# A change to a kernel

A Trainium2 kernel in Tile. Each change is traced through the code before it is run; then its result is given, and at the end why.

## The inputs

The reference program's inputs, by name, type and shape:

~~~text
x: float32 [8, 256, 1024]
ctx_4096: float32 [8, 256, 1024]
L0_attn_q_weight: float32 [1024, 1024]
L0_attn_q_scale: float32 [1024]
L0_attn_k_weight: float32 [256, 1024]
L0_attn_k_scale: float32 [256]
L0_attn_v_weight: float32 [256, 1024]
L0_attn_v_scale: float32 [256]
L0_attn_o_weight: float32 [1024, 1024]
L0_attn_o_scale: float32 [1024]
L0_xattn_Wq_d: float32 [1024, 128]
L0_xattn_W_qk: float32 [128, 1024]
L0_xattn_Wkv_d: float32 [1024, 64]
L0_xattn_Wv_u: float32 [64, 1024]
L0_ffn_U1: float32 [1024, 256]
L0_ffn_V1: float32 [256, 5504]
L0_ffn_U2: float32 [2752, 256]
L0_ffn_V2: float32 [256, 1024]
L0_ffn_b1: float32 [5504]
L0_ffn_b2: float32 [1024]
~~~

## The kernel

This version passes the check below.

~~~python
from contextlib import ExitStack
import numpy as np
import concourse.bass as bass
import concourse.tile as tile
from concourse import mybir
from concourse.masks import make_identity
from concourse._compat import with_exitstack
F32 = mybir.dt.float32
F32R = mybir.dt.float32r
U8 = mybir.dt.uint8
AF = mybir.ActivationFunctionType
ALU = mybir.AluOpType
AX = mybir.AxisListType
PSUM = bass.MemoryType.PSUM
P = 128
FMAX = float(np.finfo(np.float32).max)
@with_exitstack
def decoder_layer(
    ctx: ExitStack,
    tc: tile.TileContext,
    x: bass.AP,
    cx: bass.AP,
    qw: bass.AP,
    qs: bass.AP,
    kw: bass.AP,
    ks: bass.AP,
    vw: bass.AP,
    vs: bass.AP,
    ow: bass.AP,
    os_: bass.AP,
    wqd: bass.AP,
    wqk: bass.AP,
    wkvd: bass.AP,
    wvu: bass.AP,
    u1: bass.AP,
    v1: bass.AP,
    u2: bass.AP,
    v2: bass.AP,
    b1: bass.AP,
    b2: bass.AP,
    out: bass.AP,
):
    nc = tc.nc
    B, S, E = x.shape
    NT = B * S // P
    TB = S // P
    EC = E // P
    H, KVH, HD = 32, 8, 32
    KVD = KVH * HD
    XH, XD = 16, 64
    R = u1.shape[1]
    RC = R // P
    INTER = u2.shape[0]
    NF = (INTER + P - 1) // P
    FULL = INTER // P
    LAST = INTER - FULL * P
    xf = x.rearrange("b (t p) e -> (b t) p e", p=P)
    cf = cx.rearrange("b (t p) e -> (b t) p e", p=P)
    of = out.rearrange("b (t p) e -> (b t) p e", p=P)
    const = ctx.enter_context(tc.tile_pool(name="const", bufs=1, side="left"))
    stat = ctx.enter_context(tc.tile_pool(name="stat", bufs=1, side="left"))
    small = ctx.enter_context(tc.tile_pool(name="small", bufs=4, side="left"))
    dram = ctx.enter_context(tc.tile_pool(name="dram", bufs=1, space=bass.MemoryType.DRAM))
    wt = ctx.enter_context(tc.tile_pool(name="weights", bufs=1, side="right"))
    psA = ctx.enter_context(tc.tile_pool(name="psA", bufs=2, space=PSUM))
    psB = ctx.enter_context(tc.tile_pool(name="psB", bufs=1, space=PSUM))
    pss = ctx.enter_context(tc.tile_pool(name="pss", bufs=4, space=PSUM))
    pso = ctx.enter_context(tc.tile_pool(name="pso", bufs=1, space=PSUM))
    xin = ctx.enter_context(tc.tile_pool(name="x_in", bufs=4, side="left"))
    wk_ = ctx.enter_context(tc.tile_pool(name="work", bufs=1, side="left"))
    ident = const.tile([P, P], F32, name="ident")
    make_identity(nc, ident)
    ones = const.tile([P, P], F32, name="ones")
    nc.gpsimd.memset(ones, 1.0)
    mhalf = const.tile([P, TB], F32, name="mhalf")
    nc.gpsimd.memset(mhalf, -0.5)
    x1 = dram.tile([NT, P, E], F32, name="x1")
    x2 = dram.tile([NT, P, E], F32, name="x2")
    dve, act = nc.vector.tensor_copy, nc.scalar.copy
    turn = [0]
    def bank(shape, name):
        turn[0] += 1
        if turn[0] % 3 == 1:
            return psB.tile(shape, F32, tag="psB", name=name)
        return psA.tile(shape, F32, tag="psA", name=name)
    def moments(mv, j, xs):
        st = small.tile([P, 2, 6], F32, tag="st", name="st")
        for h in range(2):
            nc.vector.bn_stats(st[:, h, :], xs[:, h * 512 : (h + 1) * 512])
        nc.vector.bn_aggr(mv[:, j, :], st.rearrange("p a b -> p (a b)"))
    def inv_std(rs, mv):
        nc.gpsimd.tensor_scalar_add(rs, mv[:, :, 1], 1e-5)
        nc.gpsimd.tensor_tensor(rs, rs, mhalf[:, : rs.shape[1]], ALU.pow)
    idle, credit = [], [0.0]
    def need(st):
        while not st.ready:
            idle.pop(0)()
    def statistics(st, mv, rs, tiles, first=False):
        st.ready = False
        def piece(j, h):
            if h == 0:
                st.six = small.tile([P, 2, 6], F32, tag="st", name="st")
            nc.vector.bn_stats(st.six[:, h, :], tiles[j][:, h * 512 : (h + 1) * 512])
            if h == 1:
                nc.vector.bn_aggr(mv[:, j, :], st.six.rearrange("p a b -> p (a b)"))
                if j == TB - 1:
                    inv_std(rs, mv)
                    st.ready = True
        pieces = [lambda j=j, h=h: piece(j, h) for j in range(TB) for h in range(2)]
        idle[:] = pieces + idle if first else idle + pieces
    mv2 = [stat.tile([P, TB, 2], F32, name=f"mv2_{b}") for b in range(B)]
    rs2 = [stat.tile([P, TB], F32, name=f"rs2_{b}") for b in range(B)]
    mv3 = [stat.tile([P, TB, 2], F32, name=f"mv3_{b}") for b in range(B)]
    rs3 = [stat.tile([P, TB], F32, name=f"rs3_{b}") for b in range(B)]
    def normed_half(x_, mv, rs, h):
        xn = wk_.tile([P, 512], F32, tag="xn", name="xn", bufs=2)
        nc.vector.tensor_scalar(
            xn, x_[:, h * 512 : (h + 1) * 512], mv, rs, ALU.subtract, ALU.mult
        )
        return xn
    def four_T(src, name):
        ps = bank([P, 4, P], name)
        for k in range(4):
            nc.tensor.transpose(ps[:, k, :], src[:, k * P : (k + 1) * P], ident)
        return ps
    class State:
        pass
    later, ripe = [], []
    def settle():
        now = list(ripe)
        ripe[:] = later
        later.clear()
        for f in now:
            f()
    class Part:
        def __init__(self, us, main, ahead=None):
            self.us, self.main, self.todo = us, main, ahead
        def ahead(self):
            if self.todo is not None:
                self.todo()
                self.todo = None
    queue = []
    def run_part():
        settle()
        p = queue.pop(0)
        p.ahead()
        if queue:
            queue[0].ahead()
        p.main()
        credit[0] += p.us
        while idle and credit[0] > 1.7:
            credit[0] -= 1.7
            idle.pop(0)()
        if not idle:
            credit[0] = 0.0
    qT_w = [wt.tile([P, EC, P], F32R, tag=f"qw{c}", name=f"qT_w{c}") for c in range(EC)]
    kT_w = wt.tile([P, EC, KVD], F32R, tag="kw", name="kT_w")
    vT_w = wt.tile([P, EC, KVD], F32R, tag="vw", name="vT_w")
    oT_w = wt.tile([P, EC, E], F32R, tag="ow", name="oT_w")
    v_sc = wt.tile([P, KVD], F32, tag="v_sc", name="v_sc")
    o_sc = wt.tile([P, E], F32, tag="o_sc", name="o_sc")
    def load_x(b):
        out = []
        for t in range(TB):
            xs = xin.tile([P, E], F32, tag="xin", name="xs")
            nc.sync.dma_start(xs, xf[b * TB + t])
            out.append(xs)
        return out
    xb, xr = {}, {}
    prow = wk_.tile([20, P], F32, tag="z", name="prow", bufs=2)
    for gh in range(2):
        nc.sync.dma_start(
            prow[gh * 4 : (gh + 1) * 4, :].rearrange("r (j d) -> r j d", d=HD),
            qs[gh * 512 : (gh + 1) * 512].rearrange("(j r d) -> r j d", j=4, r=4),
        )
    nc.sync.dma_start(prow[8:10, :], ks.rearrange("(c p) -> c p", p=P))
    nc.sync.dma_start(prow[10:12, :], vs.rearrange("(c p) -> c p", p=P))
    nc.sync.dma_start(prow[12:20, :], os_.rearrange("(c p) -> c p", p=P))
    pcol = wt.tile([P, 20], F32, name="pcol")
    ps = bank([P, 20], "ps_p")
    nc.tensor.transpose(ps, prow, ident[:20, :20])
    nc.vector.tensor_copy(pcol, ps)
    scol = wt.tile([P, 20], F32, name="scol")
    blocks = []
    def block(put, t, col, w, q=False, o=False):
        a = State()
        a.put, a.t, a.col, a.rows, a.q, a.o = put, t, col, w, q, o
        blocks.append(a)
    def columns(dst, t):
        return lambda e0: dst[:, e0 : e0 + 4, t * P : (t + 1) * P]
    for t in range(2):
        block(columns(kT_w, t), t, 8 + t, kw)
    for c in range(2):
        block(columns(qT_w[c], 0), c, c, qw, q=True)
    for t in range(2):
        block(columns(vT_w, t), t, 10 + t, vw)
    for c in range(2, EC):
        block(columns(qT_w[c], 0), c, c, qw, q=True)
    for t in range(EC):
        block(columns(oT_w, t), t, 12 + t, ow, o=True)
    room = ["oh1a", "oh1b", "ol1a", "ol1b", "oh0b", "ol0b", "oh0a", "ol0a"]
    where = room + room[:6] + room[:4] + room[:2]
    after = {}
    for i in range(len(room), len(where)):
        last = max(k for k in range(i) if where[k] == where[i])
        after.setdefault(last, []).append(i)
    def weight_load(i):
        a = blocks[i]
        a.w = wk_.tile([P, E], F32, tag=where[i], name="w")
        if a.q:
            gh, r = a.t // 4, a.t % 4
            for j in range(4):
                r0 = ((gh * 4 + j) * 4 + r) * HD
                nc.sync.dma_start(a.w[j * HD : (j + 1) * HD, :], a.rows[r0 : r0 + HD, :])
        elif a.o:
            rows = a.rows[a.t * P : (a.t + 1) * P, :]
            for c in range(EC):
                nc.sync.dma_start(
                    a.w[:, c * P : (c + 1) * P].rearrange("p (j d) -> p j d", d=HD),
                    rows.rearrange("p (g j r d) -> p g r j d", g=2, j=4, r=4)[:, c // 4, c % 4],
                )
        else:
            nc.sync.dma_start(a.w, a.rows[a.t * P : (a.t + 1) * P, :])
    def weight_sum(i):
        a = blocks[i]
        total = small.tile([P, 1], F32, tag="rs", name="total")
        nc.vector.tensor_reduce(total, a.w, AX.X, ALU.add, apply_absolute_value=True)
        s = small.tile([P, 1], F32, tag="s", name="s")
        nc.vector.tensor_scalar(s, total, 1.0 / E, 1e-8, ALU.mult, ALU.max)
        nc.gpsimd.tensor_scalar_mul(total, total, 0.0)
        nc.gpsimd.tensor_add(s, s, total)
        nc.gpsimd.tensor_mul(scol[:, a.col : a.col + 1], s, pcol[:, a.col : a.col + 1])
    def weight_turn(i):
        a = blocks[i]
        for h in range(2):
            nc.scalar.activation(
                a.put(4 * h), four_T(a.w[:, h * 512 : (h + 1) * 512], "ps_w"), AF.Sign
            )
    def weight_next(i):
        weight_turn(i)
        weight_sum(i)
        for k in after.get(i, []):
            weight_load(k)
    def scale_part(col0, n, dst):
        box = {}
        def ahead():
            box["dg"] = wk_.tile([P, n, P], F32, tag="xn", name="dg", bufs=2)
            for k in range(n):
                nc.gpsimd.tensor_scalar_mul(
                    box["dg"][:, k, :], ident, scol[:, col0 + k : col0 + k + 1]
                )
        def main():
            ps = bank([P, n, P], "ps_d")
            for k in range(n):
                nc.tensor.matmul(ps[:, k, :], ones, box["dg"][:, k, :], start=True, stop=True)
            nc.vector.tensor_copy(dst, ps.rearrange("p k c -> p (k c)"))
        return Part(0.3 * n, main, ahead)
    def weight(i):
        return Part(1.1, lambda: weight_next(i))
    def split(hi, lo, src):
        nc.scalar.copy(hi, src)
        nc.vector.tensor_sub(lo, src, hi)
    def nan_to_num(dst, y, shape, then):
        fin = wk_.tile(shape, U8, tag="fin", name="fin", bufs=2)
        tmp = wk_.tile(shape, F32, tag="z", name="tmp", bufs=2)
        nc.vector.tensor_scalar(dst, y, 0.0, 1e6, ALU.max, ALU.min)
        nc.gpsimd.tensor_scalar(tmp, y, 0.0, -1e6, ALU.min, ALU.max)
        nc.gpsimd.tensor_add(dst, dst, tmp)
        nc.vector.tensor_scalar(fin, y, 0.0, 0.0, ALU.mult, ALU.is_equal)
        def finish():
            nc.vector.copy_predicated(dst, fin, y)
            if then is not None:
                then()
        later.append(finish)
    def ln_parts(st, b):
        def ahead(q):
            t, h = q // 2, q % 2
            need(st)
            st.xn = getattr(st, "xn", {})
            st.xn[q] = normed_half(xb[b][t], st.mv[:, t, 0:1], st.rs[:, t : t + 1], h)
        def main(q):
            t, h = q // 2, q % 2
            if q == 0:
                st.xh = wk_.tile([P, EC, S], F32R, tag="xh", name="xh")
                st.xl = wk_.tile([P, EC, S], F32R, tag="xl", name="xl")
            ps = four_T(st.xn.pop(q), "ps_t")
            e4, t4 = slice(h * 4, (h + 1) * 4), slice(t * P, (t + 1) * P)
            split(st.xh[:, e4, t4], st.xl[:, e4, t4], ps)
        return [Part(0.5, lambda q=q: main(q), lambda q=q: ahead(q)) for q in range(2 * TB)]
    def ln_moments(st, b):
        st.mv = small.tile([P, TB, 2], F32, tag="mv1", name="mv1")
        st.rs = small.tile([P, TB], F32, tag="rs1", name="rs1")
        statistics(st, st.mv, st.rs, xb[b], first=True)
    def proj_T(st, w, col0, dst, then=None):
        box = {}
        def main(i):
            if i == 0:
                box["ps"] = bank([P, 2, S], "ps_q")
                box["y"] = wk_.tile([P, 2, S], F32, tag="y", name="y", bufs=2)
            ps, y = box["ps"], box["y"]
            for e in range(EC):
                for x_ in (st.xh, st.xl):
                    nc.tensor.matmul(
                        ps[:, i, :],
                        w(i, e),
                        x_[:, e, :],
                        start=(e == 0 and x_ is st.xh),
                        stop=(e == EC - 1 and x_ is st.xl),
                    )
            if i == 1:
                for k in range(2):
                    nc.scalar.activation(
                        y[:, k, :], ps[:, k, :], AF.Copy,
                        scale=scol[:, col0 + k : col0 + k + 1],
                    )
                nan_to_num(dst(), y, [P, 2, S], then)
        return [Part(2.0, lambda i=i: main(i)) for i in range(2)]
    def first_chunk(st, w, col, dst, scale=None):
        ps = bank([P, S], "ps_q1")
        for e in range(EC):
            for x_ in (st.xh, st.xl):
                nc.tensor.matmul(
                    ps, w(e), x_[:, e, :],
                    start=(e == 0 and x_ is st.xh),
                    stop=(e == EC - 1 and x_ is st.xl),
                )
        y = wk_.tile([P, S], F32, tag="y", name="y1", bufs=2)
        nc.scalar.activation(y, ps, AF.Copy, scale=scol[:, col : col + 1])
        fin = wk_.tile([P, S], U8, tag="fin", name="fin", bufs=2)
        tmp = wk_.tile([P, S], F32, tag="z", name="tmp", bufs=2)
        nc.vector.tensor_scalar(dst, y, 0.0, 1e6, ALU.max, ALU.min)
        nc.vector.tensor_scalar(tmp, y, 0.0, -1e6, ALU.min, ALU.max)
        nc.vector.tensor_scalar(fin, y, 0.0, 0.0, ALU.mult, ALU.is_equal)
        nc.vector.tensor_add(dst, dst, tmp)
        nc.vector.copy_predicated(dst, fin, y)
        if scale is not None:
            nc.vector.tensor_scalar_mul(dst, dst, scale)
    def q_parts(st, c0):
        return proj_T(
            st, lambda i, e: qT_w[c0 + i][:, e, :], c0, lambda: st.qT[:, c0 : c0 + 2, :]
        )
    K_SCALE = float(1.0 / np.sqrt(np.float32(HD)))
    def k_parts(st):
        def dst():
            st.kT = wk_.tile([P, 2, S], F32, tag="kT", name="kT", bufs=2)
            st.qT = wk_.tile([P, EC, S], F32, tag="qT", name="qT", bufs=2)
            return st.kT
        def then():
            nc.vector.tensor_scalar_mul(st.kT, st.kT, K_SCALE)
        return proj_T(st, lambda i, e: kT_w[:, e, i * P : (i + 1) * P], 8, dst, then)
    def v_parts(st):
        box = {}
        def main(t):
            if t == 0:
                box["ps"] = bank([P, TB, KVD], "ps_v")
                box["y"] = wk_.tile([P, TB, KVD], F32, tag="y", name="y", bufs=2)
            ps, y = box["ps"], box["y"]
            for e in range(EC):
                for x_ in (st.xh, st.xl):
                    nc.tensor.matmul(
                        ps[:, t, :],
                        x_[:, e, t * P : (t + 1) * P],
                        vT_w[:, e, :],
                        start=(e == 0 and x_ is st.xh),
                        stop=(e == EC - 1 and x_ is st.xl),
                    )
            if t == TB - 1:
                for k in range(TB):
                    nc.vector.tensor_mul(y[:, k, :], ps[:, k, :], v_sc)
                st.v = wk_.tile([P, TB, KVD], F32, tag="v", name="v", bufs=2)
                nan_to_num(st.v, y, [P, TB, KVD], None)
        return [Part(2.0, lambda t=t: main(t)) for t in range(TB)]
    def o_parts(st, t, h):
        b = st.b
        g = b * TB + t
        box = {}
        def main(half):
            if half == 0:
                box["ps"] = bank([P, 512], "ps_o")
            ps = box["ps"]
            for c in range(half * EC // 2, (half + 1) * EC // 2):
                for o_ in (st.oh, st.ol):
                    nc.tensor.matmul(
                        ps,
                        o_[c // 4][:, c % 4, t * P : (t + 1) * P],
                        oT_w[:, c, h * 512 : (h + 1) * 512],
                        start=(c == 0 and o_ is st.oh),
                        stop=(c == EC - 1 and o_ is st.ol),
                    )
            if half:
                y = wk_.tile([P, 512], F32, tag="y", name="y", bufs=2)
                nc.vector.tensor_mul(y, ps, o_sc[:, h * 512 : (h + 1) * 512])
                z = wk_.tile([P, 512], F32, tag="z", name="z", bufs=2)
                def then():
                    xs = xr[b][t][:, h * 512 : (h + 1) * 512]
                    nc.gpsimd.tensor_add(xs, xs, z)
                    if h == 1:
                        later.append(leave)
                def leave():
                    nc.gpsimd.dma_start(x1[g], xr[b][t])
                    if t == TB - 1:
                        statistics(xts[b], mv2[b], rs2[b], xr[b])
                nan_to_num(z, y, [P, 512], then)
        return [Part(2.0, lambda i=i: main(i)) for i in range(2)]
    def turned(p):
        ps = bank([P, TB, S], "ps_pt")
        for k in range(TB):
            for t in range(TB):
                nc.tensor.transpose(
                    ps[:, k, t * P : (t + 1) * P], p[:, t, k * P : (k + 1) * P], ident
                )
        pT = wk_.tile([P, TB, S], F32, tag="pT", name="pT", bufs=4)
        nc.scalar.copy(pT, ps)
        return pT
    class Self:
        def __init__(self, st, c):
            self.st, self.c = st, c
        def scores(self):
            st, c = self.st, self.c
            s = [pss.tile([P, TB, S], F32, tag="pss", name="s") for _ in range(4)]
            for t in range(TB):
                for j in range(4):
                    p0 = 32 * j
                    nc.tensor.matmul(
                        s[j][:, t, :],
                        st.qT[p0 : p0 + 32, c, t * P : (t + 1) * P],
                        st.kT[p0 : p0 + 32, c // 4, :],
                        start=True,
                        stop=True,
                    )
            return s
        def sums(self):
            self.po = pso.tile([P, 2, S], F32, tag="pso", name="po")
            for t in range(TB):
                nc.tensor.transpose(
                    self.po[:4, 1, t * P : (t + 1) * P], self.sm[:, t, :], ident
                )
            self.rT = wk_.tile([4, S], F32, tag="rT", name="rT")
            nc.vector.tensor_copy(self.rT, self.po[:4, 1, :])
        def spread(self):
            self.rb = wk_.tile([P, S], F32, tag="rb", name="rb")
            nc.scalar.dma_start(
                self.rb,
                self.rT.unsqueeze(1).to_broadcast([4, HD, S]),
            )
        def weighted(self, pTs):
            for k in range(TB):
                for j in range(4):
                    g, p0 = 4 * (self.c // 4) + j, 32 * j
                    nc.tensor.matmul(
                        self.po[p0 : p0 + 32, 0, :],
                        self.st.v[:, k, g * HD : (g + 1) * HD],
                        pTs[j][:, k, :],
                        start=(k == 0),
                        stop=(k == TB - 1),
                    )
        def early(self):
            pass
        def late(self):
            st, c = self.st, self.c
            if c == 0:
                i = st.b % 2
                st.oh, st.ol = [
                    [wk_.tile([P, 4, S], F32R, tag=f"{n}{i}{h}", name=n) for h in "ab"]
                    for n in ("oh", "ol")
                ]
            nc.vector.tensor_mul(self.rb, self.po[:, 0, :], self.rb)
            split(st.oh[c // 4][:, c % 4, :], st.ol[c // 4][:, c % 4, :], self.rb)
    class Cross:
        def __init__(self, st, c):
            self.st, self.c = st, c
        def scores(self):
            st, c = self.st, self.c
            s = [pss.tile([P, TB, S], F32, tag="pss", name="s") for _ in range(4)]
            for i in range(2):
                for t in range(TB):
                    for j in range(2):
                        p0 = XD * j
                        nc.tensor.matmul(
                            s[2 * i + j][:, t, :],
                            st.cqk[p0 : p0 + XD, 2 * c + i, t * P : (t + 1) * P],
                            st.ckv[p0 : p0 + XD, :],
                            start=True,
                            stop=True,
                        )
            return s
        def sums(self):
            pass
        def spread(self):
            pass
        def weighted(self, pTs):
            self.po = pso.tile([P, 2, S], F32, tag="pso", name="po")
            for i in range(2):
                for k in range(TB):
                    for j in range(2):
                        nc.tensor.matmul(
                            self.po[XD * j : XD * (j + 1), i, :],
                            self.st.ckvT[:, k, :],
                            pTs[2 * i + j][:, k, :],
                            start=(k == 0),
                            stop=(k == TB - 1),
                        )
        def early(self):
            self.ol = wk_.tile([P, 2, S], F32, tag=("oh0a", "oh0b")[self.c % 2], name="ol")
            nc.vector.tensor_copy(self.ol, self.po)
        def late(self):
            ps = bank([P, TB, 4 * XD], "ps_o")
            for t in range(TB):
                for i in range(2):
                    nc.tensor.matmul(
                        ps[:, t, i * P : (i + 1) * P],
                        self.ol[:, i, t * P : (t + 1) * P],
                        xw.wvu[:, 2 * self.c + i, :],
                        start=True,
                        stop=True,
                    )
            y = wk_.tile([P, TB, 4 * XD], F32, tag="y", name="y", bufs=2)
            nc.vector.tensor_mul(
                y.rearrange("p t (h d) -> p (t h) d", h=4),
                ps.rearrange("p t (h d) -> p (t h) d", h=4),
                self.sm.rearrange("p t h -> p (t h)").unsqueeze(2).to_broadcast([P, 4 * TB, XD]),
            )
            for t in range(TB):
                xs = self.st.x[t][:, self.c * 4 * XD : (self.c + 1) * 4 * XD]
                nc.gpsimd.tensor_add(xs, xs, y[:, t, :])
    def step(cur, prev, parts, extra=None):
        s = cur.scores()
        nm = small.tile([P, 4, TB], F32, tag="nm", name="nm")
        cur.sm = small.tile([P, TB, 4], F32, tag="sm", name="sm")
        due = prev.prev if prev is not None else None
        if due is not None:
            due.early()
        pTs = []
        for j in range(4):
            nc.vector.tensor_reduce(nm[:, j, :], s[j], AX.X, ALU.max, negate=True)
            if prev is not None:
                pTs.append(turned(prev.p[j]))
        for p in queue[: min(parts, 2)]:
            p.ahead()
        if due is not None:
            due.late()
        cur.p, cur.prev = [], prev
        exps = []
        def exp(j, t):
            if t == 0:
                cur.p.append(wk_.tile([P, TB, S], F32, tag="p", name="p", bufs=4))
            nc.scalar.activation(
                cur.p[j][:, t, :], s[j][:, t, :], AF.Exp,
                bias=nm[:, j, t : t + 1], accum_out=cur.sm[:, t, j : j + 1],
            )
        exps = [(j, t) for j in range(4) for t in range(TB)]
        pe, sc = 0.0, 1.0
        for k in range(parts):
            pe += queue[0].us
            while exps and sc < pe:
                exp(*exps.pop(0))
                sc += 0.49
            if k and k == parts - 1 and prev is not None:
                prev.spread()
            run_part()
            if k == 0 and prev is not None:
                prev.sums()
            if k == 0 and extra is not None:
                extra()
        for e in exps:
            exp(*e)
        if parts < 2 and prev is not None:
            if not parts:
                prev.sums()
            prev.spread()
        if not parts and extra is not None:
            extra()
        nc.vector.reciprocal(cur.sm, cur.sm)
        if prev is not None:
            prev.weighted(pTs)
            prev.prev = None
        return cur
    xw = State()
    xs_of = {}
    def cross_weights():
        w = wt.tile([P, 2, E], F32, tag="kw", name="w_down")
        xw.wqd = w[:, 0, :].rearrange("p (e l) -> p e l", e=EC)
        xw.wkvd = w[:, 1, :].rearrange("p (e a l) -> p e a l", e=EC, a=2)
        w = wt.tile([P, 2, E], F32, tag="vw", name="w_up")
        xw.wqk = w[:, 0, :]
        xw.wvu = w[:, 1, :].rearrange("p (i c) -> p i c", i=EC)
        nc.gpsimd.memset(w[:, 1, :], 0.0)
        nc.sync.dma_start(xw.wqd, wqd.rearrange("(e p) l -> p e l", p=P))
        nc.sync.dma_start(xw.wqk, wqk)
        for i in range(2):
            nc.sync.dma_start(xw.wkvd[:, :, i, :], wkvd.rearrange("(e p) l -> p e l", p=P))
        for j in range(2):
            nc.sync.dma_start(
                xw.wvu[XD * j : XD * (j + 1), :, XD * j : XD * (j + 1)],
                wvu.rearrange("l (i j d) -> l i j d", j=2, d=XD)[:, :, j, :],
            )
    def cross_x(st):
        st.x = []
        if st.b >= 3:
            need(fbs[(st.b - 3) // 2].half[(st.b - 3) % 2])
        for t in range(TB):
            xs = wt.tile([P, E], F32, tag=f"qw{2 * (st.b % 3) + t}", name="x1t")
            nc.sync.dma_start(xs, x1[st.b * TB + t])
            st.x.append(xs)
    def cross_c(st):
        st.c = []
        for t in range(TB):
            c = wt.tile([P, E], F32, tag=f"qw{6 + t}", name="c")
            nc.sync.dma_start(c, cf[st.b * TB + t])
            st.c.append(c)
    def ctx_parts(st, copies):
        def main(q):
            t, h = q // 2, q % 2
            if q == 0:
                st.cT = wk_.tile([P, EC, S], F32, tag="xh", name="cT")
            ps = four_T(st.c[t][:, h * 512 : (h + 1) * 512], "ps_c")
            copies[h](st.cT[:, h * 4 : (h + 1) * 4, t * P : (t + 1) * P], ps)
        return [Part(0.5, lambda q=q: main(q)) for q in range(2 * TB)]
    def ckv_part(st):
        def main():
            ps = bank([P, S], "ps_k")
            for e in range(EC):
                nc.tensor.matmul(
                    ps,
                    xw.wkvd[:, e].rearrange("p a l -> p (a l)"),
                    st.cT[:, e, :],
                    start=(e == 0),
                    stop=(e == EC - 1),
                )
            both = wk_.tile([P, 2, S], F32, tag="kT", name="ckv", bufs=2)
            st.ckv = both[:, 0, :]
            st.ckvT = both[:, 1, 0:P].rearrange("p (k l) -> p k l", k=TB)
            nc.vector.tensor_copy(st.ckv, ps)
        return [Part(3.5, main)]
    def ckvT_part(st):
        def main():
            ps = bank([P, TB, XD], "ps_kt")
            for k in range(TB):
                nc.tensor.transpose(
                    ps[:, k, :], st.ckv[0:XD, k * P : (k + 1) * P], ident[0:XD, 0:XD]
                )
            nc.vector.tensor_copy(st.ckvT, ps)
        return [Part(0.3, main)]
    def lnx_parts(st):
        def ahead(q):
            t, h = q // 2, q % 2
            need(st)
            st.xn = getattr(st, "xn", {})
            st.xn[q] = normed_half(st.x[t], mv2[st.b][:, t, 0:1], rs2[st.b][:, t : t + 1], h)
        def main(q):
            t, h = q // 2, q % 2
            if q == 0:
                st.xT = wk_.tile([P, EC, S], F32, tag="xl", name="xT")
            ps = four_T(st.xn.pop(q), "ps_t")
            dve(st.xT[:, h * 4 : (h + 1) * 4, t * P : (t + 1) * P], ps)
        return [Part(0.5, lambda q=q: main(q), lambda q=q: ahead(q)) for q in range(2 * TB)]
    def cq_part(st):
        def main():
            ps = bank([P, S], "ps_q")
            for e in range(EC):
                nc.tensor.matmul(
                    ps, xw.wqd[:, e, :], st.xT[:, e, :], start=(e == 0), stop=(e == EC - 1)
                )
            st.cq = wk_.tile([P, S], F32, tag="v", name="cq", bufs=2)
            nc.vector.tensor_scalar_mul(st.cq, ps, 1.0 / 8.0)
        return [Part(3.5, main)]
    def cqk_parts(st, copies):
        def main(i):
            if i == 0:
                st.cqk = wk_.tile([P, EC, S], F32, tag="qT", name="cqk", bufs=2)
            ps = bank([P, 2, S], "ps_qk")
            for k in range(2):
                c = 2 * i + k
                nc.tensor.matmul(
                    ps[:, k, :], xw.wqk[:, c * P : (c + 1) * P], st.cq, start=True, stop=True
                )
            copies[i % 2](st.cqk[:, 2 * i : 2 * i + 2, :], ps)
        return [Part(0.9, lambda i=i: main(i)) for i in range(EC // 2)]
    def x_leave(st):
        for t in range(TB):
            nc.gpsimd.dma_start(x2[st.b * TB + t], st.x[t])
        statistics(fbs[st.b // 2].half[st.b % 2], mv3[st.b], rs3[st.b], st.x)
    BT = 2 * TB
    W = BT * P
    NB = NT // BT
    fw = State()
    def v1_of(r, i, f, n):
        if r == 0:
            return fw.v1a[:, i * INTER + f * P : i * INTER + f * P + n]
        return fw.v1b[i][f // 8][:, (f % 8) * P : (f % 8) * P + n]
    def ffn_load_a():
        w = wt.tile([P, EC * E], F32, tag="ow", name="w_ffn")
        fw.v1a = w[:, 0 : 2 * INTER]
        fw.u1 = w[:, 2 * INTER : 2 * INTER + EC * R].rearrange("p (e r) -> p e r", e=EC)
        nc.sync.dma_start(fw.u1, u1.rearrange("(e p) r -> p e r", p=P))
        nc.sync.dma_start(fw.v1a, v1[0:P, :])
        fw.b2 = wt.tile([P, E], F32, tag="o_sc", name="b2_sb")
        nc.sync.dma_start(fw.b2, b2.partition_broadcast(P))
    def ffn_load_b():
        tags = ["oh1a", "oh1b", "ol1a", "ol1b", "ol0a", "ol0b"]
        fw.v1b = []
        for i in range(2):
            row = []
            for k in range(3):
                n = min(1024, INTER - k * 1024)
                w = wk_.tile([P, 1024], F32, tag=tags[i * 3 + k], name="v1b")
                c0 = i * INTER + k * 1024
                nc.sync.dma_start(w[:, 0:n], v1[P : 2 * P, c0 : c0 + n])
                row.append(w)
            fw.v1b.append(row)
    def ffn_bias_load():
        fw.b1_row = wk_.tile([2 * NF, P], F32, tag="rT", name="b1_row")
        nc.gpsimd.memset(fw.b1_row, 0.0)
        for i in range(2):
            nc.sync.dma_start(
                fw.b1_row[i * NF : i * NF + FULL, :],
                b1[i * INTER : i * INTER + FULL * P].rearrange("(c p) -> c p", p=P),
            )
            if LAST:
                nc.sync.dma_start(
                    fw.b1_row[i * NF + FULL : i * NF + FULL + 1, 0:LAST],
                    b1[i * INTER + FULL * P : (i + 1) * INTER].unsqueeze(0),
                )
    def ffn_bias():
        ps = bank([P, 2 * NF], "ps_b")
        nc.tensor.transpose(ps, fw.b1_row, ident[: 2 * NF, : 2 * NF])
        fw.b1 = wt.tile([P, 2 * NF], F32, tag="v_sc", name="b1_col")
        nc.vector.tensor_copy(fw.b1, ps)
    fw.u2 = []
    def u2_load(k, tile):
        w = tile.rearrange("p (f r) -> p f r", r=R)
        f0 = 4 * k
        n = min(4, FULL - f0)
        nc.sync.dma_start(
            w[:, 0:n, :], u2[f0 * P : (f0 + n) * P, :].rearrange("(f p) r -> p f r", p=P)
        )
        if LAST and f0 + n == FULL and n < 4:
            nc.sync.dma_start(w[0:LAST, n, :], u2[FULL * P : INTER, :])
        fw.u2.append(w)
    def ffn_load_u2():
        for k in range(4):
            u2_load(k, xin.tile([P, E], F32, tag="xin", name="u2_sb"))
    def ffn_load_end():
        for k in range(4, (NF + 3) // 4):
            u2_load(k, wk_.tile([P, E], F32, tag=("oh0a", "oh0b")[k - 4], name="u2_sb"))
    def ffn_load_v2():
        fw.v2 = wt.tile([P, RC, E], F32, tag="kw", name="v2_sb")
        for r in range(RC):
            nc.sync.dma_start(fw.v2[:, r, :], v2[r * P : (r + 1) * P, :])
    fbs = []
    for i in range(NB):
        fb = State()
        fb.i = i
        fb.half = [State(), State()]
        fbs.append(fb)
    def ffn_x(fb):
        while idle:
            idle.pop(0)()
        fb.x = []
        for j in range(BT):
            xs = wt.tile([P, E], F32, tag=f"qw{4 * ((fb.i + 1) % 2) + j}", name="x2t")
            nc.sync.dma_start(xs, x2[fb.i * BT + j])
            fb.x.append(xs)
    def head_parts(fb):
        def ahead(q):
            j, h = q // 2, q % 2
            b = fb.i * 2 + j // TB
            need(fb.half[j // TB])
            fb.xn = getattr(fb, "xn", {})
            fb.xn[q] = normed_half(
                fb.x[j], mv3[b][:, j % TB, 0:1], rs3[b][:, j % TB : j % TB + 1], h
            )
        def main(q):
            j, h = q // 2, q % 2
            if q == 0:
                fb.xT = [
                    wk_.tile([P, 4, W], F32, tag="qT", name="xT0", bufs=2),
                    wk_.tile([P, 4, W], F32, tag="xl", name="xT1"),
                ]
            ps = psA.tile([P, 4, P], F32, tag="psA", name="ps_t")
            xn = fb.xn.pop(q)
            for k in range(4):
                nc.tensor.transpose(ps[:, k, :], xn[:, k * P : (k + 1) * P], ident)
            (dve if h else act)(fb.xT[h][:, :, j * P : (j + 1) * P], ps)
        def factor(r):
            if r == 0:
                if fb.i % 2 == 0:
                    fb.pT = wk_.tile([P, RC, W], F32, tag="xh", name="pT")
                else:
                    fb.pT = fw.late[:, 0:RC, :]
            ps = psA.tile([P, W], F32, tag="psA", name="ps_p")
            for e in range(EC):
                nc.tensor.matmul(
                    ps,
                    fw.u1[:, e, r * P : (r + 1) * P],
                    fb.xT[e // 4][:, e % 4, :],
                    start=(e == 0),
                    stop=(e == EC - 1),
                )
            (dve if r else act)(fb.pT[:, r, :], ps)
        return [Part(0.5, lambda q=q: main(q), lambda q=q: ahead(q)) for q in range(2 * BT)] + [
            Part(7.0, lambda r=r: factor(r)) for r in range(RC)
        ]
    def hidden(fb, f):
        n = P if f < FULL else LAST
        hs = []
        for i in range(2):
            ps = pss.tile([P, W], F32, tag="pss", name="ps_h")
            for r in range(RC):
                nc.tensor.matmul(
                    ps[:n],
                    v1_of(r, i, f, n),
                    fb.pT[:, r, :],
                    start=(r == 0),
                    stop=(r == RC - 1),
                )
            hs.append(ps)
        bg = fw.b1[:n, f : f + 1]
        bu = fw.b1[:n, NF + f : NF + f + 1]
        sg = wk_.tile([P, W], F32, tag="p", name="sg", bufs=4)
        nc.scalar.activation(sg[:n], hs[0][:n], AF.Sigmoid, bias=bg)
        nc.vector.scalar_tensor_tensor(sg[:n], hs[0][:n], bg, sg[:n], ALU.add, ALU.mult)
        ac = wk_.tile([P, W], F32, tag="pT", name="ac", bufs=4)
        nc.vector.scalar_tensor_tensor(ac[:n], hs[1][:n], bu, sg[:n], ALU.add, ALU.mult)
        return ac, n
    def down(fb, f, ac, n):
        if f == 0:
            fb.zs = [
                pso.tile([P, W], F32, tag="pso", name="ps_z0"),
                psB.tile([P, W], F32, tag="psB", name="ps_z1"),
            ]
        for r in range(RC):
            nc.tensor.matmul(
                fb.zs[r],
                fw.u2[f // 4][:n, f % 4, r * P : (r + 1) * P],
                ac[:n],
                start=(f == 0),
                stop=(f == NF - 1),
            )
        if f == NF - 1:
            fb.zT = fw.late[:, RC : 2 * RC, :]
            for r, copy in enumerate((dve, act)):
                copy(fb.zT[:, r, :], fb.zs[r])
    def tail(fb, j):
        for h in range(E // 512):
            ps = psA.tile([P, 512], F32, tag="psA", name="ps_o")
            for r in range(RC):
                nc.tensor.matmul(
                    ps,
                    fb.zT[:, r, j * P : (j + 1) * P],
                    fw.v2[:, r, h * 512 : (h + 1) * 512],
                    start=(r == 0),
                    stop=(r == RC - 1),
                )
            y = wk_.tile([P, 512], F32, tag="y", name="y", bufs=2)
            nc.vector.tensor_add(y, ps, fw.b2[:, h * 512 : (h + 1) * 512])
            xs = fb.x[j][:, h * 512 : (h + 1) * 512]
            nc.gpsimd.tensor_add(xs, xs, y)
        nc.sync.dma_start(of[fb.i * BT + j], fb.x[j])
    sts, xts = [], []
    for b in range(B):
        for l in (sts, xts):
            st = State()
            st.b = b
            l.append(st)
    def mixed(a, b):
        out = []
        for i in range(max(len(a), len(b))):
            out += a[i : i + 1] + b[i : i + 1]
        return out
    def o_all(st):
        return [o_parts(st, t, h) for t in range(TB) for h in range(2)]
    def self_plan(b):
        st = sts[b]
        if b == 0:
            nxt = sts[1]
            v0 = v_parts(st)
            ln, k, v = ln_parts(nxt, 1), k_parts(nxt), v_parts(nxt)
            return [
                [weight(4), weight(5), v0[0], scale_part(10, 2, v_sc)]
                + [weight(6), v0[1], weight(7)],
                mixed(q_parts(st, 2) + q_parts(st, 4), [weight(8), weight(9), weight(10)]),
                mixed(q_parts(st, 6), [weight(11), weight(12)]),
                ln[:2] + [weight(13)] + ln[2:],
                mixed(k, [weight(14), weight(15)]),
                mixed(v, [weight(16), weight(17)]),
                mixed(q_parts(nxt, 0), [weight(18), scale_part(12, 4, o_sc[:, 0:512])])
                + [weight(19)],
                mixed(q_parts(nxt, 2), [scale_part(16, 4, o_sc[:, 512:1024])]),
            ]
        o = o_all(sts[b - 1])
        if b + 1 < B:
            nxt = sts[b + 1]
            ln = ln_parts(nxt, b + 1)
            return [
                q_parts(st, 4) + q_parts(st, 6),
                mixed(o[0], ln[:2]),
                mixed(o[1], ln[2:]),
                k_parts(nxt),
                o[2] + v_parts(nxt),
                o[3],
                q_parts(nxt, 0),
                q_parts(nxt, 2),
            ]
        x0 = xts[0]
        ln = lnx_parts(x0)
        return [
            q_parts(st, 4) + q_parts(st, 6),
            o[0],
            o[1],
            mixed(o[2], ln[:2]),
            mixed(o[3], ln[2:]),
            ctx_parts(x0, (dve, act)) + ckv_part(x0),
            cq_part(x0) + ckvT_part(x0),
            cqk_parts(x0, (dve, act)),
        ]
    o7 = []
    def cross_plan(b):
        if b + 1 == B:
            hp = head_parts(fbs[0])
            return [hp[0:4], hp[4:8], hp[8:9], hp[9:10]]
        x_ = xts[b + 1]
        o = o_all(sts[B - 1]) if b == 0 else o7
        o7[:] = o
        c, ln = ctx_parts(x_, (dve, act)), lnx_parts(x_)
        k, q, t, u = ckv_part(x_), cq_part(x_), ckvT_part(x_), cqk_parts(x_, (dve, act))
        if b == 0:
            return [c + k, mixed(o[0], ln[:2]), ln[2:] + q, t + u + o[1]]
        return [c + ln[:2], k + ln[2:], q + (o[b + 1] if b < 3 else []), t + u]
    def self_extra(b, c):
        if b == 0 and c == 1:
            return lambda: ln_moments(sts[1], 1)
        if b + 2 < B and c == EC - 1:
            return lambda: ln_moments(sts[b + 2], b + 2)
    def cross_extra(b, c):
        if c == 2 and b:
            return lambda: x_leave(xts[b - 1])
        if b == 4 and c == 1:
            return ffn_bias
    def self_loads(b, c):
        if c == 0 and b and b - 1 not in xr:
            xr[b - 1] = load_x(b - 1)
        if c == 4 and b + 2 < B:
            xb[b + 2] = load_x(b + 2)
        if b == B - 2 and c == 6:
            cross_weights()
        if b == B - 1:
            if c == 1:
                cross_x(xts[0])
                cross_c(xts[0])
            if c == 2:
                cross_x(xts[1])
                xr[b] = load_x(b)
    def cross_loads(b, c):
        if c == 1 and b + 2 < B:
            cross_c(xts[b + 2])
        if c == 3 and b + 2 < B:
            cross_x(xts[b + 2])
        if c == 0:
            if b == 0:
                cross_c(xts[1])
            if b == 2:
                ffn_load_a()
            if b == 3:
                ffn_load_b()
                ffn_bias_load()
            if b == 4:
                ffn_load_u2()
        if b == B - 2 and c == 3:
            ffn_x(fbs[0])
            ffn_load_v2()
    with tc.manual_schedule(
        engines={
            mybir.EngineType.PE,
            mybir.EngineType.DVE,
            mybir.EngineType.Activation,
            mybir.EngineType.Pool,
            mybir.EngineType.SP,
        }
    ):
        st = sts[0]
        xb[0] = load_x(0)
        for i in range(len(room)):
            weight_load(i)
        ln_moments(st, 0)
        need(st)
        weight_turn(0)
        st.xh = wk_.tile([P, EC, S], F32R, tag="xh", name="xh")
        st.xl = wk_.tile([P, EC, S], F32R, tag="xl", name="xl")
        lo = []
        for q in range(2 * TB):
            t, h = q // 2, q % 2
            xn = wk_.tile([P, 512], F32, tag="p", name="xn0", bufs=4)
            nc.vector.tensor_scalar(
                xn, xb[0][t][:, h * 512 : (h + 1) * 512],
                st.mv[:, t, 0:1], st.rs[:, t : t + 1], ALU.subtract, ALU.mult,
            )
            ps = pss.tile([P, 4, P], F32, tag="pss", name="ps_t")
            for k in range(4):
                nc.tensor.transpose(ps[:, k, :], xn[:, k * P : (k + 1) * P], ident)
            e4, t4 = slice(h * 4, (h + 1) * 4), slice(t * P, (t + 1) * P)
            nc.scalar.copy(st.xh[:, e4, t4], ps)
            lo.append((st.xl[:, e4, t4], ps, st.xh[:, e4, t4]))
        for a in lo:
            nc.vector.tensor_sub(*a)
        weight_turn(1)
        for i in range(2):
            weight_sum(i)
        for i in range(2):
            for k in after.get(i, []):
                weight_load(k)
        st.kT = wk_.tile([P, 2, S], F32, tag="kT", name="kT", bufs=2)
        st.qT = wk_.tile([P, EC, S], F32, tag="qT", name="qT", bufs=2)
        for i in range(2):
            first_chunk(
                st, lambda e: kT_w[:, e, i * P : (i + 1) * P], 8 + i, st.kT[:, i, :], K_SCALE
            )
            weight_next(2 + i)
        for i in range(2):
            first_chunk(st, lambda e: qT_w[i][:, e, :], i, st.qT[:, i, :])
        xb[1] = load_x(1)
        prev = None
        for kind, sts_, plan, loads, extra, n in (
            (Self, sts, self_plan, self_loads, self_extra, EC),
            (Cross, xts, cross_plan, cross_loads, cross_extra, XH // 4),
        ):
            for b in range(B):
                ps_ = plan(b)
                for p in ps_:
                    queue.extend(p)
                for c in range(n):
                    loads(b, c)
                    prev = step(kind(sts_[b], c), prev, len(ps_[c]), extra(b, c))
        pairs = [(fb, f) for fb in fbs for f in range(NF)]
        acs = {}
        def hidden_next(n):
            acs[n] = hidden(*pairs[n])
        prev.prev.early()
        pTs = [turned(p) for p in prev.p]
        prev.prev.late()
        fw.late = None
        hidden_next(0)
        prev.weighted(pTs)
        hidden_next(1)
        prev.early()
        prev.late()
        ffn_load_end()
        fw.late = wt.tile([P, 2 * RC, W], F32, tag="vw", name="late")
        settle()
        settle()
        lag = 2
        for n in range(2, len(pairs) + lag):
            fb, f = pairs[n] if n < len(pairs) else (None, n)
            if fb is not None:
                hidden_next(n)
                if fb.i == 0 and f == 3:
                    x_leave(xts[B - 1])
                elif idle:
                    idle.pop(0)()
                if fb.i + 1 < NB:
                    if f == 6:
                        ffn_x(fbs[fb.i + 1])
                    if f == 8:
                        hp = head_parts(fbs[fb.i + 1])
                        queue.extend(hp)
                        queue[0].ahead()
                    if 9 <= f < 9 + len(hp):
                        run_part()
            m = n - lag
            down(*pairs[m], *acs.pop(m))
            if fb is not None and fb.i and 2 <= f < 2 + BT:
                tail(fbs[fb.i - 1], f - 2)
        for j in range(BT):
            tail(fbs[NB - 1], j)
_INS = [
    "x", "ctx_4096",
    "L0_attn_q_weight", "L0_attn_q_scale", "L0_attn_k_weight", "L0_attn_k_scale",
    "L0_attn_v_weight", "L0_attn_v_scale", "L0_attn_o_weight", "L0_attn_o_scale",
    "L0_xattn_Wq_d", "L0_xattn_W_qk", "L0_xattn_Wkv_d", "L0_xattn_Wv_u",
    "L0_ffn_U1", "L0_ffn_V1", "L0_ffn_U2", "L0_ffn_V2", "L0_ffn_b1", "L0_ffn_b2",
]
_OUTS = [((8, 256, 1024), "float32")]
def kernel(**inputs):
    import numpy as _np
    import concourse.bacc as _bacc
    import concourse.tile as _tile
    from concourse import mybir as _mybir
    from concourse.bass_utils import run_bass_kernel_spmd as _run
    nc = _bacc.Bacc("TRN2", target_bir_lowering=False, num_devices=1)
    arrays, args = {}, []
    for name in _INS:
        a = _np.ascontiguousarray(inputs[name])
        arrays[f"in_{name}_dram"] = a
        args.append(nc.dram_tensor(f"in_{name}_dram", a.shape, _mybir.dt.from_np(a.dtype), kind="ExternalInput").ap())
    for i, (shape, dtype) in enumerate(_OUTS):
        dt = _mybir.dt.from_np(_np.dtype(dtype))
        args.append(nc.dram_tensor(f"out_{i}_dram", shape, dt, kind="ExternalOutput").ap())
    with _tile.TileContext(nc) as tc:
        decoder_layer(tc, *args)
    r = _run(nc, [arrays], core_ids=[0])
    got = tuple(r.results[0][f"out_{i}_dram"] for i in range(len(_OUTS)))
    return got[0]
~~~

## The check

Each version is built for the chip and then run in the instruction-level simulator with its race detector on. The run must end, and the outputs must be finite and agree with the reference within bounds. A version can fail by a data race, a semaphore race, a deadlock, NaN or inf, wrong values, a read of memory that it has not written, or a refusal by the build. The simulator fills memory that was never written with NaN and refuses most reads of bytes that still belong to an earlier tile. Tile gives a tile its slot at its first write; tiles of one tag take their slots in the order in which the code first writes them, while other ready work may be reordered; a deadlock over slots is found when the kernel is built.

## Change 1, to the kernel above

~~~diff
--- before.py
+++ after.py
@@ -108,10 +108,11 @@
                     st.ready = True
         pieces = [lambda j=j, h=h: piece(j, h) for j in range(TB) for h in range(2)]
         idle[:] = pieces + idle if first else idle + pieces
-    mv2 = [stat.tile([P, TB, 2], F32, name=f"mv2_{b}") for b in range(B)]
-    rs2 = [stat.tile([P, TB], F32, name=f"rs2_{b}") for b in range(B)]
-    mv3 = [stat.tile([P, TB, 2], F32, name=f"mv3_{b}") for b in range(B)]
-    rs3 = [stat.tile([P, TB], F32, name=f"rs3_{b}") for b in range(B)]
+    moved = stat.tile([P, B, 12], F32, name="moved")
+    mv2 = [moved[:, b, 0:4].rearrange("p (t v) -> p t v", v=2) for b in range(B)]
+    mv3 = [moved[:, b, 4:8].rearrange("p (t v) -> p t v", v=2) for b in range(B)]
+    rs2 = [moved[:, b, 8:10] for b in range(B)]
+    rs3 = [moved[:, b, 10:12] for b in range(B)]
     def normed_half(x_, mv, rs, h):
         xn = wk_.tile([P, 512], F32, tag="xn", name="xn", bufs=2)
         nc.vector.tensor_scalar(
@@ -412,6 +413,7 @@
         pT = wk_.tile([P, TB, S], F32, tag="pT", name="pT", bufs=4)
         nc.scalar.copy(pT, ps)
         return pT
+    out_ps = [pso.tile([P, 2, S], F32, tag="pso", name="po")]
     class Self:
         def __init__(self, st, c):
             self.st, self.c = st, c
@@ -430,15 +432,16 @@
                     )
             return s
         def sums(self):
-            self.po = pso.tile([P, 2, S], F32, tag="pso", name="po")
+            self.po = out_ps[0]
             for t in range(TB):
                 nc.tensor.transpose(
                     self.po[:4, 1, t * P : (t + 1) * P], self.sm[:, t, :], ident
                 )
+        def rows(self):
             self.rT = wk_.tile([4, S], F32, tag="rT", name="rT")
             nc.vector.tensor_copy(self.rT, self.po[:4, 1, :])
         def spread(self):
-            self.rb = wk_.tile([P, S], F32, tag="rb", name="rb")
+            self.rb = wk_.tile([P, S], F32, tag="rb", name="rb", bufs=2)
             nc.scalar.dma_start(
                 self.rb,
                 self.rT.unsqueeze(1).to_broadcast([4, HD, S]),
@@ -485,6 +488,8 @@
                         )
             return s
         def sums(self):
+            pass
+        def rows(self):
             pass
         def spread(self):
             pass
@@ -533,8 +538,14 @@
         pTs = []
         for j in range(4):
             nc.vector.tensor_reduce(nm[:, j, :], s[j], AX.X, ALU.max, negate=True)
+            if j == 1 and prev is not None:
+                prev.rows()
             if prev is not None:
                 pTs.append(turned(prev.p[j]))
+                if j == 0:
+                    prev.sums()
+                if j == 2:
+                    prev.spread()
         for p in queue[: min(parts, 2)]:
             p.ahead()
         if due is not None:
@@ -555,19 +566,11 @@
             while exps and sc < pe:
                 exp(*exps.pop(0))
                 sc += 0.49
-            if k and k == parts - 1 and prev is not None:
-                prev.spread()
             run_part()
-            if k == 0 and prev is not None:
-                prev.sums()
             if k == 0 and extra is not None:
                 extra()
         for e in exps:
             exp(*e)
-        if parts < 2 and prev is not None:
-            if not parts:
-                prev.sums()
-            prev.spread()
         if not parts and extra is not None:
             extra()
         nc.vector.reciprocal(cur.sm, cur.sm)
~~~

### Trace

1. The hunks, in order.
 - Hunk 1 replaces 32 `stat` tiles by one tile `moved` [P, 8, 12] F32. `mv2`, `mv3`, `rs2` and `rs3` become views of columns 0:4, 4:8, 8:10 and 10:12.
 - Hunk 2 adds `out_ps`, one PSUM tile of tag `pso` (bufs=1, 2 KiB, one bank).
 - Hunk 3 makes `Self.sums` use `out_ps[0]`, splits off `rows` (tag `rT`) and gives tag `rb` two slots.
 - Hunk 4 adds an empty `Cross.rows`.
 - Hunk 5 puts `prev.sums()` at j==0, `prev.rows()` at j==1 and `prev.spread()` at j==2 in `step`.
 - Hunk 6 removes the old `sums` and `spread` calls.

2. Views of `moved`. For each b the ranges 0:4, 4:8, 8:10, 10:12 are disjoint and end at 12. `mv[:, j, :]` is [P, 2] for `bn_aggr`, as before, and `mv[:, :, 1]` is [P, 2] with step 2. `rs.shape[1]` is 2, so `mhalf[:, : rs.shape[1]]` matches. The scalars `mv2[st.b][:, t, 0:1]` and `rs2[st.b][:, t : t + 1]` are [P, 1] F32 at multiples of 4 bytes. Every operand starts at partition 0.
 Who writes them before `normed_half` reads? `need(st)` runs idle pieces until `inv_std` has been issued, and the two `bn_aggr` calls come earlier in that list. The names are the same and the bytes are written.

3. SBUF space, in bytes per partition, small tiles padded to 32.
 - const: 512 + 512 + 32 = 1056.
 - small: `st` 64×4, plus six tags of 32×4 = 1024.
 - weights: 8×4096 + 8192 + 8192 + 32768 + 1024 + 4096 + 96 + 96 = 87232.
 - x_in: 16384.
 - work before: xn 4096, z 4096, fin 1024, xh 8192, xl 8192, y 4096, kT 4096, qT 16384, v 4096, pT 8192, rT 1024, rb 1024, eight oh/ol tags 32768, p 8192; sum 105472.
 - stat before: 32×32 = 1024. Total before: 212192.
 - After: stat is 8×12×4 = 384 and rb grows by 1024, so the total is 212576.
 The Trainium skill's SBUF page gives 224 KiB less a 16 KiB descriptor carveout, about 208 KiB, or 212992. The new version is a few hundred bytes below that. Without the packing in hunk 1 it would be 213216, above it. It fits, narrowly.

4. PSUM space: psA 2, psB 1, pss 4, pso 1, eight banks as before. `out_ps` is written first in the second step, so it holds no slot before then.

5. First trips.
 - Step 0: `prev` is None; none of the moved calls runs.
 - Step 1: prev = Self 0, due = None. After the j=0 reduction and `turned(prev.p[0])`, PE transposes `sm` [P, 4] into `po[:4, 1, ...]`. Who wrote `sm`? Step 0 ended with all exps and `nc.vector.reciprocal(cur.sm, cur.sm)`, so it is complete.
 - DVE then reduces j=1 and copies `po[:4, 1, :]`, fully written by two 128-column transposes, to `rT`. ACT issues the DMA after its copy for `turned(prev.p[2])`.
 - `prev.weighted(pTs)` fills half 0 at the end. `prev` is always the same object between these calls, so `rT` and `rb` exist under those names.

6. Does `sums` of step 2 destroy what the older item has not read? In step 2, prev = Self 1 and due = Self 0. `due.late()` follows the j loop and reads `self.po[:, 0, :]`, while `sums` has already written half 1 of the same tile. The columns differ: half 0 is bytes 0–1023 and half 1 is 1024–2047.
 The PSUM page says a starting write clears written bits over the whole bank in its quadrants, but not data. Self 0's sums are finished, since its `stop=(k == TB - 1)` matmul was issued in step 1. Half 0 therefore keeps its values for `late`.

7. Can half 0 be overwritten before `late`? `prev.weighted` comes after `due.late()` in the code and writes the same tile, so its PE writes depend on the DVE read. Within it each j has its own quadrant, `p0 = 32 * j`, so the `start` of one j does not clear another's bits. Both k of one j lie in one quadrant, and no other write enters that bank between them.

8. Bank conflict on the shared bank. `rows` reads what `sums` writes, so DVE waits for PE. `late` follows `rows` on DVE and `weighted` waits for `late`. The next `sums` follows `weighted` on PE. It also follows the reads of `rows` and `late` of the preceding step, which that `weighted` waited for. PE and DVE therefore alternate on the bank. All these matmuls contract over 128 partitions, so no different row tiles meet there.

9. Slots of `rb`. In step n, `spread` takes a slot for item n-1 while item n-2's `rb` lives until `due.late()` later in that step. Item n-3's was released by `late` of step n-1. Two are live, with bufs=2. One slot would have stuck, because the DMA's wait would stand before `late`; the second slot closes that.
 `rT`: item n-2's DMA was issued in step n-1, so the new `rows` waits only for an earlier DMA.

10. Cycle of waits in step n. DVE: early, reduce 0, reduce 1, `rows`. PE: scores, `turned(0)`, `sums`, `turned(1)`. ACT: copies, DMA. `rows` waits for `sums`, which waits for `sm` of the previous step and for bank readers issued earlier. The `turned` banks need releases by copies already earlier in the code. The reductions need only `scores`. Every wait points backwards in code order.

11. Change from Self to Cross. In Cross step 0, prev is the last Self, which runs sums, rows, spread and weighted. In step 1, due is that Self: `early` is empty, `late` reads `out_ps` for the last time, then Cross 0's `weighted` first writes a new `pso` tile. Its slot wait is on that earlier `late`. Cross's `sums`, `rows` and `spread` are all `pass`. The later `pso` tile for `ps_z0` follows the last `early`.

12. Removed calls. The old code ran `spread` once per step for every `parts`; the new loop runs each call once, at j = 0, 1, 2, whatever `parts` is. The `rb` DMA ends before `late` of the next step, where `tensor_mul(self.rb, ...)` reads it through the tracked tile. The reuse of tag `rT` by `b1_row` comes at Cross b=3, after the last `spread`.

13. Weighing. No fault was found. The riskiest access is `sums` of one item writing a bank whose other half the previous item has yet to read. It is closed by the disjoint halves and by `due.late()` standing before `prev.weighted(pTs)`. What remains is the narrow SBUF margin of a few hundred bytes. The forecast is a pass.

Verdict before the run: it passes the check (chance of passing: 90 in 100).

### Result

The version passed the check. It also gave the right result on a Trainium2 chip.

## Why change 1 passed

A near version deadlocked:

~~~text
DeadlockException: Deadlock detected!
Tile rb_919 (needed by I-920, InstDMACopy from kernel.py::443) is waiting for a slot of tag 'rb' (without tag= or offset=, a tile's tag is its name) of pool 'work' (bufs=1); all of that tag's slots are held by rb_664.
Tile ps_w_969 (needed by I-970, InstMatmult from kernel.py::124) is waiting for a slot of tag 'psA' of pool 'psA' (bufs=2); all of that tag's slots are held by ps_pt_922, ps_w_963.
Tile w_982 (needed by I-983, InstDMACopy from kernel.py::218) is waiting for a slot of tag 'ol1b' of pool 'work' (bufs=1); all of that tag's slots are held by w_386.
[cut]
~~~

From that version to this one:

~~~diff
--- before.py
+++ after.py
@@ -109,8 +109,9 @@
         pieces = [lambda j=j, h=h: piece(j, h) for j in range(TB) for h in range(2)]
         idle[:] = pieces + idle if first else idle + pieces
-    mv2 = [stat.tile([P, TB, 2], F32, name=f"mv2_{b}") for b in range(B)]
-    rs2 = [stat.tile([P, TB], F32, name=f"rs2_{b}") for b in range(B)]
-    mv3 = [stat.tile([P, TB, 2], F32, name=f"mv3_{b}") for b in range(B)]
-    rs3 = [stat.tile([P, TB], F32, name=f"rs3_{b}") for b in range(B)]
+    moved = stat.tile([P, B, 12], F32, name="moved")
+    mv2 = [moved[:, b, 0:4].rearrange("p (t v) -> p t v", v=2) for b in range(B)]
+    mv3 = [moved[:, b, 4:8].rearrange("p (t v) -> p t v", v=2) for b in range(B)]
+    rs2 = [moved[:, b, 8:10] for b in range(B)]
+    rs3 = [moved[:, b, 10:12] for b in range(B)]
     def normed_half(x_, mv, rs, h):
         xn = wk_.tile([P, 512], F32, tag="xn", name="xn", bufs=2)
@@ -437,8 +438,9 @@
                     self.po[:4, 1, t * P : (t + 1) * P], self.sm[:, t, :], ident
                 )
+        def rows(self):
             self.rT = wk_.tile([4, S], F32, tag="rT", name="rT")
             nc.vector.tensor_copy(self.rT, self.po[:4, 1, :])
         def spread(self):
-            self.rb = wk_.tile([P, S], F32, tag="rb", name="rb")
+            self.rb = wk_.tile([P, S], F32, tag="rb", name="rb", bufs=2)
             nc.scalar.dma_start(
                 self.rb,
@@ -487,4 +489,6 @@
             return s
         def sums(self):
+            pass
+        def rows(self):
             pass
         def spread(self):
@@ -535,7 +539,9 @@
         for j in range(4):
             nc.vector.tensor_reduce(nm[:, j, :], s[j], AX.X, ALU.max, negate=True)
+            if j == 1 and prev is not None:
+                prev.rows()
             if prev is not None:
                 pTs.append(turned(prev.p[j]))
-                if j == 1:
+                if j == 0:
                     prev.sums()
                 if j == 2:
~~~

The riskiest spot is `prev.spread()` at `j == 2`. It takes an `rb` slot for item n-1 while item n-2's `rb` is unread until `due.late()` later in the same step. Two are live, and `bufs=2` on `rb` covers both; the slot taken is that of item n-3, whose `late` ran in the previous step.

The near version had one slot. Its message says `rb_919`, needed by an `InstDMACopy`, waits while `rb_664` holds the only slot. In the code that holder is freed only after `late`, where `nc.vector.tensor_mul(self.rb, ...)` and `split` read it. `split` includes `nc.scalar.copy(hi, src)`, issued behind `nc.scalar.dma_start` on the same engine, so the wait closes on itself. The `ps_pt_922` line fits: copies out of `turned` queue behind that DMA on ScalarE (likely). Rule, from the message and the code: a tag with one slot cannot take its next tile before the old one's last reader, so where `tc.manual_schedule` fixes an engine's order, the build deadlocks if that reader is issued behind the new tile's first write on the same engine.

The second slot costs 1024 bytes. Hunk 1 gives back 640, so the total is 212576 against about 212992; without the packing it would be 213216 (not run).

The trace in hindsight. The forecast was right. Step 9 decided it: it counted two live `rb` tiles and said one slot "would have stuck, because the DMA's wait would stand before `late`", which the near run confirms. It left out that `split`'s ScalarE copy stands behind that DMA, but its conclusion holds. The byte sums of step 3 recount correctly: 212192 before, 212576 after, a few hundred bytes spare. One clause of step 7 is false: `weighted` loops k outside j, so between the two k of one j the other three j do write that bank; they lie in other quadrants, so the step's conclusion holds. The result settles the doubts about space, about the shared `pso` bank and about slot cycles; the chip run gave the right result too. No step rested on left-out lines.

To carry over. When a load into a tag is moved earlier than the last read of that tag's previous tile, count the live tiles against `bufs`, and see whether that last reader sits behind the load on the same engine; then add up the bytes of the extra slot.
